# A change to a kernel

A Trainium2 kernel in raw Bass. Each change is traced through the code before it is run; then its result is given, and at the end why.

## The inputs

From the reference program:

~~~python
kernel_name = 'mk_adaln_d1_jaxref_r8_98fe88'
~~~

The reference program's inputs, by name, type and shape:

~~~text
L0_attn_x: float32 [4, 512, 256]
L0_attn_Wq: float32 [256, 256]
L0_attn_Wk: float32 [64, 256]
L0_attn_Wv: float32 [64, 256]
L0_attn_Wo: float32 [256, 256]
L0_ffn_router_w: float32 [8, 256]
L0_ffn_gate_w: float32 [8, 512, 256]
L0_ffn_up_w: float32 [8, 512, 256]
L0_ffn_down_w: float32 [8, 256, 512]
L0_c: float32 [4, 256]
L0_wmod: float32 [256, 1536]
~~~

## The kernel

This version passes the check below. Parts that the changes do not touch are left out, as marked.

~~~python
from contextlib import ExitStack
import concourse.bass as bass
import concourse.mybir as mybir
F32 = mybir.dt.float32
F32R = mybir.dt.float32r
BF16 = mybir.dt.bfloat16
F16 = mybir.dt.float16
I32 = mybir.dt.int32
ALU = mybir.AluOpType
ACT = mybir.ActivationFunctionType
AX = mybir.AxisListType
P = 128
# ... lines 13 to 17 left out
SHIFT_A, SCALE_A, GATE_A, SHIFT_B, SCALE_B, GATE_B = range(6)
def adaln_block(nc, x, wqT, wkT, wvT, woT, routerT, gateT, upT, downT, cT, wmod, out):
    B, N, C = x.shape
    KC = C // P
    TT = N // P
    NT = B * TT
    T = B * N
    KV = wkT.shape[1]
    QKV = C + 2 * KV
    D = 16
    H = C // D
    G = KV // D
    R = H // G
    HG = H + G
# ... lines 32 to 39 stand in the diff
    S = 2
    TSLOTS = T // P
    ITEMS = E * TSLOTS // S
    ROW = C + E + C
    RING = 4
    SW = S * P
    GATE_ROW, SHIFT_ROW, SCALE_ROW = 0, 2 * B, 3 * B
    ctx = ExitStack()
    with ctx:
# ... lines 49 to 52 left out
        def sb(name, shape, dt=F32):
            return ctx.enter_context(nc.sbuf_tensor(name, shape, dt))
        def att(name, shape, dt=F32):
            return attention_only.enter_context(nc.sbuf_tensor(name, shape, dt))
        def sem(name):
            return ctx.enter_context(nc.semaphore(name))
        def sems(names):
            return [sem(n) for n in names.split()]
        x_all = sb("x_all", [P, NT, C])
        logits = sb("logits", [P, NT, E])
# ... lines 63 to 69 stand in the diff
        ones_b = sb("ones_b", [P, P], BF16)
        slot_row = sb("slot_row", [P, P, NT], F16)
        slot_tile = sb("slot_tile", [P, TSLOTS, NT, E], F16)
# ... lines 73 to 77 left out
        rt_before = sb("rt_before", [P, NT, E])
        keep = sb("keep", [P, NT, E])
        keep_b = sb("keep_b", [P, NT, E], BF16)
# ... lines 81 to 88 stand in the diff
        w_r = att("w_r", [P, KC, E])
        mod_cols = att("mod_cols", [P, 2, KC, B])
        silu_c = att("silu_c", [P, KC, B])
        silu_t = att("silu_t", [P, KC, B])
        stats1 = att("stats1", [P, NT, 6])
        mean_var1 = att("mean_var1", [P, NT, 2])
        var_eps1 = att("var_eps1", [P, NT])
        rstd1 = att("rstd1", [P, NT])
# ... lines 97 to 99 left out
        rstd = att("rstd", [P, TT])
        idle_v = att("idle_v", [P, 1])
        xhat = att("xhat", [P, TT, C])
        h_nat = att("h_nat", [P, TT, C])
        hT = att("hT", [P, KC, N])
        mods = att("mods", [P, 2, KC])
        qkv = att("qkv", [P, TT, QKV])
        squares = att("squares", [P, QKV])
# ... lines 108 to 120 stand in the diff
        prod = att("prod", [P, TT, R, D])
        dots = att("dots", [P, TT, R])
        y_nat = att("y_nat", [P, TT, C])
        attention_only.close()
# ... lines 125 to 147 left out
        sel = sb("sel", [P, RING, S, 1 + E + C])
        silu_g = sb("silu_g", [P, 2, 2 * SW])
        a_full = sb("a_full", [P, 2, 2 * SW])
        a_hi = sb("a_hi", [P, KI, SW], F32R)
        a_lo = sb("a_lo", [P, KI, SW], F32R)
        y_sel = sb("y_sel", [P, S, C])
# ... lines 154 to 171 stand in the diff
         h_done, h_out, h_turned, hT2_done, logit_ps, logit_done) = sems(
            "yT2_ps yT2_done o_ps o_gated x2_done idle_v_done bn_done ln_stats ln_eps ln_rstd xhat2_done h_scaled "
            "h_done h_out h_turned hT2_done logit_ps logit_done")
        token_ready, rt_step, rt_exp, rt_kept, w_out, rank_ps, one_done, lists_ps, idx_ready, meta_ready = sems(
            "token_ready rt_step rt_exp rt_kept w_out rank_ps one_done lists_ps idx_ready meta_ready")
        (w_rounded, w_ready, gate_ps, up_ps, silu_ready, a_ready, a_rounded, a_split, down_ps, turned, sel_hi, sel_lo,
         w_copied, first_listed, in_listed, out_listed, gathered, scattered, y_ready) = sems(
            "w_rounded w_ready gate_ps up_ps silu_ready a_ready a_rounded a_split down_ps turned sel_hi sel_lo "
# ... lines 180 to 182 left out
        ROUTE_STEPS = 12
        NCONST = 6
        FREE = 2
# ... lines 186 to 198 left out
        def walk_items(eng, body, between):
            with eng.Fori(0, E // 2) as e2:
                for half in range(2):
# ... lines 202 to 208 left out
                    with eng.If(n > 3):
                        with eng.Fori(3, TSLOTS // S) as i:
                            with eng.If(n > i):
                                body(e, e2, False, before + i, half)
        GATES = 64
        @block.sync
        def _(sp):
            sp.sem_inc(h_out, 16)
            sp.dma_start(silu_c[:, :, :], cT.rearrange("(k p) b -> p k b", p=P)).then_inc(c_in, 16)
# ... lines 218 to 226 stand in the diff
                             x[b].rearrange("(t p) c -> p t c", p=P)).then_inc(x_in, 16)
            def load_weights(e, apart=False):
                for n in range(3):
                    if n and apart:
                        sp.wait_ge(w_loaded[n - 1], 16 * (e + 1))
                    sp.dma_start(w_in[n][:, :].rearrange("p (k n) -> p k n", k=w_src[n].shape[2]),
                                 w_src[n][e]).then_inc(w_loaded[n], 16)
            load_weights(0)
            sp.wait_ge(row_copied, 2)
            sp.dma_start(mod_table[:, :], mod_small[0:B, :]).then_inc(mod_out, 16)
            sp.wait_ge(mod_out, 16)
            for n, m in enumerate((GATE_A, GATE_B, SHIFT_B, SCALE_B)):
                a = (m - GATE_A) * C
                sp.dma_start(mod_rows[:, n * B:(n + 1) * B, :], mod_table[:, a:a + C].rearrange(
                    "(o b) c -> o b c", o=1).broadcast_to([P, B, C])).then_inc(mod_in, 16)
            with sp.Fori(0, B) as b:
                sp.wait_ge(h_done, (b + 1) * TT)
# ... lines 244 to 247 left out
            sp.wait_ge(rt_kept, 4)
            sp.dma_start(h_rows[0:T, C:C + E].rearrange("(t p) e -> p t e", p=P), moe_w[:, :, :]).then_inc(w_out, 16)
            with sp.Fori(1, E) as e:
                sp.wait_ge(w_ready, e * 3)
                load_weights(e, apart=True)
            sp.wait_ge(meta_ready, 1)
            items = sp.value_load(meta[0:1, 2, E - 1:E], min_val=E, max_val=ITEMS)
            sp.wait_ge(x2_out, 16 * B)
            sp.wait_ge(scattered, GATES + 32 * items)
            sp.sem_inc(all_landed, 1)
            sp.wait_ge(all_landed, 1)
        @block.gpsimd
# ... lines 260 to 281 stand in the diff
                               pattern=[[1, P]], channel_multiplier=-1).then_inc(consts, 1)
            pool.memset(ones_b[:, :], 1.0).then_inc(consts, 1)
            small = dict(allow_small_or_imprecise_dtypes=True)
            pool.iota(slot_row[:, :, :], [[1, P], [0, NT]], base=0, channel_multiplier=0, **small).then_inc(consts, 1)
            pool.iota(slot_tile[:, :, :, :], [[1, TSLOTS], [0, NT], [0, E]], base=0, channel_multiplier=0,
                      **small).then_inc(consts, 1)
            pool.iota(token[:, :, :], [[P, NT], [0, E]], base=0, channel_multiplier=1, **small).then_inc(consts, 1)
            pool.wait_ge(consts, NCONST)
# ... lines 290 to 297 stand in the diff
                               mod_rows[:, B + b:B + b + 1, :].broadcast_to([P, TT, C])).then_inc(scattered, 16)
            for b in range(B - 2, B):
                root(b)
# ... lines 301 to 348 left out
        def _(act):
            for freed, n in ((hT_done, 1), (hT2_done, 2 * KC), (probs_done, 2), (silu_ready, FREE)):
                act.sem_inc(freed, n)
            act.wait_ge(c_in, 16)
            act.activation(silu_t[:, :, :], silu_c[:, :, :], ACT.Exp, scale=-1.0).then_inc(silu_step, 1)
            def round_weights(e, half):
                for n in range(3):
                    act.wait_ge(w_loaded[n], e * 16 + 16)
                    act.copy(w_hi[half][n][:, :], w_in[n][:, :]).then_inc(w_rounded, 1)
            def scale_x(n):
                act.wait_ge(logit_ps, n + 1)
                act.wait_ge(mods_done, n + 1)
                for k in range(KC):
                    act.wait_ge(xT_ps, n * KC + k + 1)
                    act.activation(hT[:, k, :], psM[:, k, :], ACT.Identity, bias=mods[:, 0, k:k + 1],
                                   scale=mods[:, 1, k:k + 1]).then_inc(hT_done, 1)
            def take_qkv(n, tiles):
# ... lines 366 to 386 stand in the diff
                    act.wait_ge(yT2_ps, p * KC + k + 1 + KC)
                    act.copy(hT[:, k, :], psM[:, k, :]).then_inc(yT2_done, 1)
            def take_h(p, nth):
# ... lines 390 to 405 stand in the diff
                        act.wait_ge(scores, b * UNITS + 2 * gk + pair + 1)
                        if pair == 0:
                            act.wait_ge(pv_done, b * TT * G + gk + 1)
                        act.activation(probs[:, gk % 4, 2 * pair:2 * pair + 2, :], psS[:, pair, :, :], ACT.Exp,
                                       scale=ATT_SCALE).then_inc(probs_done, 1)
                    if begin:
                        if gk == 1:
                            scale_x(b + 1)
                        elif gk == 3:
# ... lines 415 to 422 stand in the diff
                        if gk == 5:
                            take_y(b - 1)
                        elif gk == 13:
                            take_h(b - 1, 0)
# ... lines 427 to 432 stand in the diff
                act.wait_ge(rt_step, ROUTE_STEPS * n + 2)
                act.activation(rt_p[:, a:z, :], rt_p[:, a:z, :], ACT.Exp).then_inc(rt_exp, 1)
            attention(act, body)
# ... lines 436 to 440 left out
            def round_input(m):
                act.wait_ge(turned, m + 1)
                act.copy(hs_hi[:, :, :].rearrange("p k t -> p (k t)"), psM[:, 0, :]).then_inc(sel_hi, 1)
            def gate(m, h):
                act.wait_ge(gate_ps, 2 * m + h + 1)
                act.wait_ge(a_ready, 2 * m + h - 1 + FREE)
                act.activation(silu_g[:, h, :], psS[:, 0, h, :], ACT.Silu).then_inc(silu_ready, 1)
            def round_hidden(m, h):
                act.wait_ge(a_ready, 2 * m + h + 1 + FREE)
                act.wait_ge(down_ps, 2 * m + h - 1 + FREE)
                act.copy(a_hi[:, 2 * h:2 * h + 2, :].rearrange("p i t -> p (i t)"), a_full[:, h, :]).then_inc(a_rounded, 1)
# ... lines 452 to 458 left out
            def between_experts(e, e2, half, before):
                if half == 0:
                    act.wait_ge(down_ps, 2 * before + FREE)
                    round_weights(e + 1, 1)
                else:
                    with act.If(e2 < E // 2 - 1):
                        act.wait_ge(down_ps, 2 * before + FREE)
# ... lines 466 to 470 left out
        def _(dve):
            for freed, n in ((v_done, 1), (lo_done, 1), (y_sb, 2), (yn_done, G), (idle_v_done, 1), (logit_done, 2), (a_ready, FREE),
                             (a_split, FREE), (y_ready, 1)):
                dve.sem_inc(freed, n)
# ... lines 475 to 479 left out
            dve.tensor_tensor(silu_c[:, :, :], silu_c[:, :, :], silu_t[:, :, :], ALU.mult).then_inc(silu_step, 1)
# ... lines 481 to 496 left out
            def modulate_gates(n, size, sign):
                g = mod_rows[:, n * B:(n + 1) * B, :]
                dve.tensor_scalar(size, g, -1.0, GATE_LEAST, ALU.mult, ALU.max).then_inc(gate_step, 1)
                dve.tensor_scalar(sign, g, 0.0, 2.0, ALU.is_ge, ALU.mult).then_inc(gate_step, 1)
# ... lines 501 to 503 left out
                dve.scalar_tensor_tensor(out=g, in0=sign, scalar=1.0, in1=size,
                                         op0=ALU.subtract, op1=ALU.mult).then_inc(modr_done, 1)
            def reciprocal_roots(b):
                dve.tensor_scalar(norms[:, :, 0:HG], norms[:, :, 0:HG], 1.0 / D, RMS_EPS,
                                  ALU.mult, ALU.add).then_inc(newton_step, 1)
                dve.tensor_scalar(norms[:, :, HG:ALLH], norms[:, :, HG:ALLH], L2_EPS_SQUARED, None,
                                  ALU.max).then_inc(newton_step, 1)
                z, y, t = (norms[:, :, :].rearrange("p t h -> p (t h)"), rnorm[:, :, :].rearrange("p t h -> p (t h)"),
                           newton[:, :])
                at = b * 13 + 2
                dve.wait_ge(newton_step, at)
                dve.tensor_scalar(t.bitcast(I32), z.bitcast(I32), 1, None, ALU.logical_shift_right).then_inc(newton_step, 1)
                dve.wait_ge(newton_step, at + 1)
                dve.tensor_scalar(y.bitcast(I32), t.bitcast(I32), -1.0, float(0x5f3759df), ALU.mult,
                                  ALU.add).then_inc(newton_step, 1)
                for step in range(3):
                    dve.wait_ge(newton_step, at + 3 * step + 2)
                    dve.tensor_tensor(t, y, y, ALU.mult).then_inc(newton_step, 1)
                    dve.wait_ge(newton_step, at + 3 * step + 3)
                    dve.scalar_tensor_tensor(out=t, in0=t, scalar=-0.5, in1=z, op0=ALU.mult, op1=ALU.mult).then_inc(newton_step, 1)
                    dve.wait_ge(newton_step, at + 3 * step + 4)
                    dve.scalar_tensor_tensor(out=y, in0=t, scalar=1.5, in1=y, op0=ALU.add, op1=ALU.mult).then_inc(newton_step, 1)
                dve.wait_ge(newton_step, at + 11)
            def normalise_x(n):
# ... lines 528 to 530 left out
                for tt in range(TT):
                    dve.tensor_scalar(xhat[:, tt, :], x_tile(n, tt),
                                      mean_var1[:, bass.ds(n * TT + tt, 1), 0:1].rearrange("p a b -> p (a b)"),
                                      rstd1[:, bass.ds(n * TT + tt, 1)], ALU.subtract, ALU.mult).then_inc(xhat_done, 1)
            def square_sums(n):
                for tt in range(TT):
                    dve.wait_ge(qkv_sb, n * TT + tt + 1)
                    dve.tensor_tensor(squares[:, :], qkv[:, tt, :], qkv[:, tt, :], ALU.mult).then_inc(squared, 1)
                    dve.wait_ge(squared, n * TT + tt + 1)
                    dve.tensor_reduce(norms[:, tt, :], squares[:, :].rearrange("p (h d) -> p h d", d=D), AX.X,
                                      ALU.add).then_inc(sq_sum, 1)
                    dve.wait_ge(sq_sum, n * TT + tt + 1)
            def split_heads(n, parity, tt):
                m = n * TT + tt
# ... lines 545 to 577 stand in the diff
            def finish_y(b, parity, g):
                m = b * G + g
                dve.wait_ge(yback_ps, m + 1)
                back = psM[:, g % 2, :].rearrange("p (t r w) -> p t r w", t=TT, r=R)
                dve.reciprocal(rden[:, :, :], back[:, :, :, D]).then_inc(rden_done, 1)
                dve.wait_ge(rden_done, m + 1)
                dve.tensor_tensor(yn[:, :, :, :], back[:, :, :, 0:D],
# ... lines 585 to 599 stand in the diff
                                  yn[:, :, :, :], prod[:, :, :, :], ALU.subtract).then_inc(y_done, 1)
            def add_attention(p):
                ga = mod_rows[:, bass.ds(p, 1), :].rearrange("p o c -> p (o c)")
                dve.wait_ge(h_out, 16 * p + 16)
                for tt in range(TT):
                    dve.wait_ge(o_ps, 2 * p + tt // 2 + 1)
                    dve.tensor_tensor(h_nat[:, tt, :], psM[:, tt // 2, (tt % 2) * C:(tt % 2 + 1) * C], ga,
                                      ALU.mult).then_inc(o_gated, 1)
# ... lines 608 to 620 left out
            def normalise_h(p, begin):
# ... lines 622 to 624 left out
                for tt in range(TT):
                    dve.tensor_scalar(xhat[:, tt, :], x_tile(p, tt), mean_var[:, tt, 0:1], rstd[:, tt:tt + 1],
                                      ALU.subtract, ALU.mult).then_inc(xhat2_done, 1)
            def experts_input(p):
                scale_row, shift_row = (mod_rows[:, bass.ds(at + p, 1), :].rearrange("p o c -> p (o c)")
                                        for at in (SCALE_ROW, SHIFT_ROW))
                for tt in range(TT):
                    dve.wait_ge(xhat2_done, p * TT + tt + 1)
                    dve.tensor_tensor(xhat[:, tt, :], xhat[:, tt, :], scale_row, ALU.mult).then_inc(h_scaled, 1)
# ... lines 634 to 636 left out
            def take_logits(p):
                dve.wait_ge(logit_ps, p + 1 + 3)
                dve.tensor_copy(logits[:, bass.ds(p * TT, TT), :],
                                psM[:, 1, 0:TT * E].rearrange("p (t e) -> p t e", e=E)).then_inc(logit_done, 1)
# ... lines 641 to 643 left out
            for n in range(2):
                dve.tensor_scalar(mod_cols[:, n, :, :], psM[:, 0, n * KC * B:(n + 1) * KC * B].rearrange(
                    "p (k b) -> p k b", b=B), float(n % 2), None, ALU.add).then_inc(modc_done, 1)
            dve.wait_ge(modc_done, 2)
            dve.wait_ge(ln1_rstd, 1)
# ... lines 649 to 654 stand in the diff
            split_heads(0, 0, 2)
            take_q(0, 0, 1)
            split_heads(0, 0, 3)
# ... lines 658 to 660 left out
            take_q(0, 0, 2)
            take_q(0, 0, 3)
            take_k(0, 0, 1)
            dve.wait_ge(ln1_rstd, 2)
            def body(b, parity, begin, end):
                if begin:
                    normalise_x(b + 1)
                if end:
# ... lines 669 to 675 stand in the diff
                if begin:
                    square_sums(b + 1)
                take_sums(b, 0)
                if begin:
                    reciprocal_roots(b + 1)
                    split_heads(b + 1, 1 - parity, 0)
                finish_y(b, parity, 0)
# ... lines 683 to 718 left out
            def choose_experts(n):
                a, z = ((0, NT - TT), (NT - TT, NT))[n]
                at, tiles = ROUTE_STEPS * n, z - a
# ... lines 722 to 766 left out
            at = [2 * ROUTE_STEPS]
# ... lines 768 to 773 left out
            tiles = psM[:, 1, 0:NT * E].rearrange("p (t e) -> p t e", e=E)
# ... lines 775 to 837 left out
            def split_input(m):
                dve.wait_ge(sel_hi, m + 1)
                dve.tensor_tensor(hs_lo[:, :, :].rearrange("p k t -> p (k t)"), psM[:, 0, :],
                                  hs_hi[:, :, :].rearrange("p k t -> p (k t)").bitcast(F32), ALU.subtract).then_inc(sel_lo, 1)
# ... lines 842 to 845 left out
            def product(m, h):
                dve.wait_ge(silu_ready, 2 * m + h + 1 + FREE)
                dve.wait_ge(up_ps, 2 * m + h + 1)
                dve.wait_ge(a_split, 2 * m + h - 1 + FREE)
                dve.tensor_tensor(a_full[:, h, :], psS[:, 1, h, :], silu_g[:, h, :], ALU.mult).then_inc(a_ready, 1)
            def split_hidden(m, h):
                dve.wait_ge(a_ready, 2 * m + h + 1 + FREE)
                dve.wait_ge(a_rounded, 2 * m + h + 1)
                dve.tensor_tensor(a_lo[:, 2 * h:2 * h + 2, :].rearrange("p i t -> p (i t)"), a_full[:, h, :],
                                  a_hi[:, 2 * h:2 * h + 2, :].rearrange("p i t -> p (i t)").bitcast(F32),
                                  ALU.subtract).then_inc(a_split, 1)
            def output(e1, m):
                dve.wait_ge(down_ps, 2 * m + 2 + FREE)
# ... lines 859 to 884 left out
            split_input(0)
            walk_items(dve, body, between_experts)
            items = dve.value_load(meta[0:1, 2, E - 1:E], min_val=E, max_val=ITEMS)
# ... lines 888 to 894 stand in the diff
            for n, m in enumerate((SHIFT_A, SCALE_A)):
                for k in range(KC):
                    for j in range(KC):
                        mm = pe.matmul(psM[:, 0, (n * KC + k) * B:(n * KC + k + 1) * B],
                                       w_mod[:, j, m * C + k * P:m * C + (k + 1) * P], silu_c[:, j, :],
                                       start=j == 0, stop=j == KC - 1)
            mm.then_inc(modc_ps, 1)
            def turn_x(n, first):
                pe.wait_ge(xhat_done, (n + 1) * TT)
                if not first:
                    pe.wait_ge(hT2_done, n * KC)
                    pe.wait_ge(yn_done, (n - 1) * G + G - 1)
                    pe.wait_ge(trk_done, 2 * n)
                    pe.wait_ge(tr_done, n * TT)
                    pe.wait_ge(logit_done, n)
                for k in range(KC):
                    for tt in range(TT):
                        mm = pe.transpose(psM[:, k, tt * P:(tt + 1) * P], xhat[:, tt, k * P:(k + 1) * P], ident[:, :])
                    mm.then_inc(xT_ps, 1)
            def project_qkv(n, first, pair):
                if pair == 0:
                    pe.wait_ge(hT_done, (n + 1) * KC + 1)
                    if not first:
                        pe.wait_ge(yn_done, n * G)
                else:
                    pe.wait_ge(qkv_sb, n * TT + 2)
                for tt in (2 * pair, 2 * pair + 1):
                    for k in range(KC):
                        mm = pe.matmul(psM[:, tt % 2, 0:QKV], hT[:, k, tt * P:(tt + 1) * P], w_qkv[:, k, :],
                                       start=k == 0, stop=k == KC - 1)
# ... lines 925 to 932 stand in the diff
                        pe.wait_ge(o_gated, (n - 1) * TT)
                    elif not first:
                        pe.wait_ge(yn_done, (n - 1) * G + 1 + G)
                elif tt == 2:
                    pe.wait_ge(trk_done, 2 * n + 1)
                    pe.wait_ge(tr_done, n * TT + tt)
                    if not first:
                        pe.wait_ge(yn_done, (n - 1) * G + 2 + G)
                else:
# ... lines 942 to 958 stand in the diff
                g, kt = gk // TT, gk % TT
                if u < 2:
                    pe.wait_ge(trq_done, (b + 1) * TT)
                    pe.wait_ge(tr_done, (b + 1) * TT)
# ... lines 963 to 970 stand in the diff
                if g == 0:
                    if begin:
                        pe.wait_ge(qkv_sb, (b + 2) * TT)
                    if end:
                        pe.wait_ge(yT2_done, b * KC)
                elif g == G - 1:
# ... lines 977 to 979 left out
                else:
                    if begin and g == 1:
                        pe.wait_ge(tr_done, (b + 1) * TT + 2)
                    if begin and g == 2:
                        pe.wait_ge(trk_done, 2 * (b + 1) + 2)
                    if end:
                        pe.wait_ge(o_gated, b * TT)
                for tt in range(TT):
                    mm = pe.transpose(psM[:, g % 2, tt * P:(tt + 1) * P], yT[:, g % 2, tt * P:(tt + 1) * P],
                                      ident[:, :])
                mm.then_inc(yback_ps, 1)
            def turn_outputs(p, begin):
                pe.wait_ge(y_done, (p + 1) * G)
# ... lines 993 to 995 left out
                for k in range(KC):
                    for tt in range(TT):
                        mm = pe.transpose(psM[:, k, tt * P:(tt + 1) * P], y_nat[:, tt, k * P:(k + 1) * P], ident[:, :])
                    mm.then_inc(yT2_ps, 1)
            def project_outputs(p, within):
                pe.wait_ge(yT2_done, (p + 1) * KC)
                if within:
                    pe.wait_ge(yn_done, (p + 1) * G + 1 + G)
                for tt in range(TT):
                    for k in range(KC):
                        mm = pe.matmul(psM[:, tt // 2, (tt % 2) * C:(tt % 2 + 1) * C], hT[:, k, tt * P:(tt + 1) * P],
                                       w_o[:, k, :], start=k == 0, stop=k == KC - 1)
                    if tt % 2:
                        mm.then_inc(o_ps, 1)
            def turn_h(p, nth, begin, within):
                k = KC - 1 - nth
                pe.wait_ge(h_done, (p + 1) * TT)
                if nth == 0 and begin:
                    pe.wait_ge(tr_done, (p + 3) * TT)
                elif within:
                    pe.wait_ge(yn_done, (p + 1) * G + 2 + nth + G)
                for tt in range(TT):
                    mm = pe.transpose(psM[:, k, tt * P:(tt + 1) * P], h_nat[:, tt, k * P:(k + 1) * P], ident[:, :])
                mm.then_inc(h_turned, 1)
            def route(p):
                pe.wait_ge(hT2_done, (p + 3) * KC)
                for tt in range(TT):
                    for k in range(KC):
# ... lines 1024 to 1033 stand in the diff
            for n in range(2):
                at = (GATE_A + 2 * n) * C
                for j in range(KC):
                    mm = pe.matmul(psY[0:B, n, 0:2 * C], silu_c[:, j, :], w_mod[:, j, at:at + 2 * C],
                                   start=j == 0, stop=j == KC - 1)
                mm.then_inc(modr_ps, 1)
            for pair in range(2):
# ... lines 1041 to 1047 stand in the diff
            pe.wait_ge(row_copied, 2)
            def body(b, parity, begin, end):
                pe.wait_ge(v_done, 2 * (b + 1) * TT + 1)
                for gk in range(G * TT):
                    g, kt = gk // TT, gk % TT
                    if gk + 1 < G * TT:
                        score(b, parity, 2 * gk + 2)
                        score(b, parity, 2 * gk + 3)
                    elif begin:
                        score(b + 1, 1 - parity, 0)
                        score(b + 1, 1 - parity, 1)
                    if kt == 0:
# ... lines 1060 to 1066 stand in the diff
                        if gk == 0:
                            turn_x(b + 1, False)
                        elif gk in (2, 3):
                            project_qkv(b + 1, False, gk - 2)
                        elif gk in (7, 8, 10, 11):
                            turn_q(b + 1, False, end, {7: 0, 8: 1, 10: 2, 11: 3}[gk])
                        elif gk in (9, 12):
# ... lines 1074 to 1098 left out
            pe.matmul(psM[:, 1, 0:NT * E], ones_b[:, :], kept, start=True, stop=True).then_inc(rank_ps, 1)
            pe.wait_ge(y_sb, B * G + 2)
            pe.wait_ge(probs_done, B * UNITS + 2)
            for e in range(E):
                pe.wait_ge(one_done, e + 1)
                for tt in range(NT):
                    mm = pe.matmul(psY[:, 0, e * TSLOTS:(e + 1) * TSLOTS], one_row[:, e % 2, :, tt],
                                   one_tile[:, :, tt, e], start=tt == 0, stop=tt == NT - 1)
                mm.then_inc(lists_ps, 1)
            def turn(m):
                pe.wait_ge(gathered, 32 * (m + 1))
                for k in range(KC):
                    for j in range(S):
                        mm = pe.transpose(psM[:, 0, k * SW + j * P:k * SW + (j + 1) * P], h_sel[:, j, k * P:(k + 1) * P],
                                          ident[:, :])
                mm.then_inc(turned, 1)
            def gate_up(m, half, h):
                for part, (ps, ready, used) in enumerate(((psS[:, 0, h, :], gate_ps, silu_ready),
                                                          (psS[:, 1, h, :], up_ps, a_ready))):
                    pe.wait_ge(used, 2 * m + h - 1 + FREE)
                    for i in range(2):
                        at = 0
                        for k in range(KC):
                            cols = slice(k * I + (2 * h + i) * P, k * I + (2 * h + i + 1) * P)
                            hi, lo = w_hi[half][part][:, cols], w_lo[half][part][:, cols]
                            for w, v in ((hi, hs_hi), (hi, hs_lo), (lo, hs_hi)):
                                mm = pe.matmul(ps[:, i * SW:(i + 1) * SW], w, v[:, k, :], start=at == 0, stop=at == 3 * KC - 1)
                                at += 1
                    mm.then_inc(ready, 1)
            def down(m, half, h):
# ... lines 1129 to 1131 left out
                for j in range(S):
                    tok = slice(j * P, (j + 1) * P)
                    for i in (2 * h, 2 * h + 1):
                        hi, lo = (w[half][2][:, i * C:(i + 1) * C] for w in (w_hi, w_lo))
                        for n, (v, w) in enumerate(((a_hi, hi), (a_hi, lo), (a_lo, hi))):
                            mm = pe.matmul(psY[:, j, 0:C], v[:, i, tok], w, start=i == 0 and n == 0, stop=i == KI - 1 and n == 2)
# ... lines 1138 to 1172 left out
~~~

## The check

Each version is built for the chip and then run in the instruction-level simulator with its race detector on. The run must end, and the outputs must be finite and agree with the reference within bounds. A version can fail by a data race, a semaphore race, a deadlock, NaN or inf, wrong values, a read of memory that it has not written, or a refusal by the build. The simulator fills memory that was never written with NaN and refuses most reads of bytes that still belong to an earlier tile. The race detector takes semaphore waits and drains, with what follows from them, as order. Queue order serves between TensorE's matmuls and transposes, except in the row-tile case below; on another engine it does not order a compute instruction's write after an earlier compute instruction's read, whatever the distance. It also counts as data races, when nothing orders them, two engines on one PSUM bank and 32-partition quadrant, reads included; two matmuls from different row tiles of one tiling mode into one bank and quadrant; and two Pool instructions in which different Q7 cores both read or both write the same 16 partitions, the cores being counted from each operand's start partition. A wait on an engine's compute instruction covers its earlier compute instructions. Most reads of SBUF or PSUM bytes last written under another tensor's name are refused, padding included.

## Change 1, to the kernel above

~~~diff
--- before.py
+++ after.py
@@ -32,8 +32,10 @@
     ALLH = H + 2 * G
     E, _, I = gateT.shape
     KI = I // P
-    TERMS = 6
-    QW = TERMS * D
+    PARTS = 4
+    HALF = P // 2
+    PAIRS = H // 2
+    GP = G // 2
     ATT_SCALE = float(D) ** -0.5
     UNITS = G * TT * 2
     YROWS = 32
@@ -63,7 +65,6 @@
         moe_w = sb("moe_w", [P, NT, E])
         mod_rows = sb("mod_rows", [P, 4 * B, C])
         ident = sb("ident", [P, P])
-        ident_b = sb("ident_b", [P, P], BF16)
         minus_half = sb("minus_half", [P, NT])
         tie = sb("tie", [P, E, E])
         earlier = sb("earlier", [P, P], BF16)
@@ -81,8 +82,10 @@
         w_in = [sb(f"w_in{n}", [P, I * KC]) for n in range(3)]
         setup_only = ctx.enter_context(ExitStack())
         w_mod = setup_only.enter_context(nc.sbuf_tensor("w_mod", [P, KC, 6 * C], F32))
-        mod_small = setup_only.enter_context(nc.sbuf_tensor("mod_small", [P, 4 * C], F32))
         setup_only.close()
+        heads_only = ctx.enter_context(ExitStack())
+        parted = heads_only.enter_context(nc.sbuf_tensor("parted", [P, TT, HG, PARTS, D], F32))
+        heads_only.close()
         w_hi, w_lo = ([[sb(f"{part}0_{n}", [P, I * KC], F32R) for n in range(3)]] for part in ("w_hi", "w_lo"))
         w_qkv = att("w_qkv", [P, KC, QKV])
         w_o = att("w_o", [P, KC, C])
@@ -108,13 +111,14 @@
         norms = att("norms", [P, TT, ALLH])
         rnorm = att("rnorm", [P, TT, ALLH])
         newton = att("newton", [P, TT * ALLH])
-        q6 = att("q6", [P, 2, H, TERMS, D], BF16)
-        k6 = att("k6", [P, TT, G, TERMS, D], BF16)
         vn = att("vn", [P, 2, TT, G, D])
         v_aug = att("v_aug", [P, 2, TT, G, YROWS])
-        qT = att("qT", [QW, 2, H, N], BF16)
-        kT = att("kT", [QW, 2, G, N], BF16)
+        qT = att("qT", [P, 2, PAIRS, N], F32R)
+        kT = att("kT", [P, 2, GP, N], F32R)
         probs = att("probs", [P, 4, R, N])
+        flat = probs[:, :, :, :].rearrange("p b r n -> p b (r n)")
+        w_raw = flat[:, 0, 0:KC * QKV].rearrange("p (k n) -> p k n", k=KC)
+        mod_small = flat[:, 3, 0:4 * C]
         yT = att("yT", [P, 2, N])
         rden = att("rden", [P, TT, R])
         yn = att("yn", [P, TT, R, D])
@@ -154,18 +158,16 @@
         psS = ctx.enter_context(nc.psum_tensor("psS", [P, 2, 2, 512], F32))
         psY = ctx.enter_context(nc.psum_tensor("psY", [P, 2, 512], F32))
         psM = ctx.enter_context(nc.psum_tensor("psM", [P, 2, 512], F32))
-        psM_b = psM[:, :, :].bitcast(BF16)
         c_in, wmod_in, wmod_rest_in, wattn_in, wrest_in, x0_in, x_in, x2_out, all_landed = sems(
             "c_in wmod_in wmod_rest_in wattn_in wrest_in x0_in x_in x2_out all_landed")
         w_loaded = [sem(f"w_loaded{n}") for n in range(3)]
         zeroed, ident_done, v_ones, consts, silu_step, modc_ps, modc_done, modr_ps, row_copied, mod_out, mod_in, gate_step, modr_done = sems(
             "zeroed ident_done v_ones consts silu_step modc_ps modc_done modr_ps row_copied mod_out mod_in gate_step modr_done")
         (bn1_done, ln1_stats, ln1_eps, ln1_rstd, mods_done, xhat_done, xT_ps, hT_done, qkv_ps, qkv_sb, squared, sq_sum,
-         newton_step, v_done, hi_done, rest_done, mid_done, lo_done, parts_done, q_turned, k_turned, trq_done, tr_done,
+         newton_step, v_done, w_ordered, normed, hi_done, lo_done, parts_done, q_turned, k_turned, trq_done, tr_done,
          trk_done) = sems(
             "bn1_done ln1_stats ln1_eps ln1_rstd mods_done xhat_done xT_ps hT_done qkv_ps qkv_sb squared sq_sum "
-            "newton_step v_done hi_done rest_done mid_done lo_done parts_done q_turned k_turned trq_done tr_done "
-            "trk_done")
+            "newton_step v_done w_ordered normed hi_done lo_done parts_done q_turned k_turned trq_done tr_done trk_done")
         (scores, probs_done, pv_done, y_sb, yback_ps, rden_done, yn_done, prod_done, dots_done, along_done, y_done) = sems(
             "scores probs_done pv_done y_sb yback_ps rden_done yn_done prod_done dots_done along_done y_done")
         (yT2_ps, yT2_done, o_ps, o_gated, x2_done, idle_v_done, bn_done, ln_stats, ln_eps, ln_rstd, xhat2_done, h_scaled,
@@ -218,9 +220,13 @@
             sp.dma_start(x_all[:, 0:TT, :], x[0].rearrange("(t p) c -> p t c", p=P)).then_inc(x0_in, 16)
             sp.dma_start(w_mod[:, :, 0:2 * C], wmod[:, 0:2 * C].rearrange("(k p) n -> p k n", p=P)).then_inc(wmod_in, 16)
             for w, (a, z) in ((wqT, (0, C)), (wkT, (C, C + KV)), (wvT, (C + KV, QKV))):
-                sp.dma_start(w_qkv[:, :, a:z], w.rearrange("(k p) n -> p k n", p=P)).then_inc(wattn_in, 16)
+                sp.dma_start(w_raw[:, :, a:z], w.rearrange("(k p) n -> p k n", p=P)).then_inc(wattn_in, 16)
             sp.dma_start(w_mod[:, :, 2 * C:], wmod[:, 2 * C:].rearrange("(k p) n -> p k n", p=P)).then_inc(wmod_rest_in, 16)
-            sp.dma_start(w_o[:, :, :], woT.rearrange("(k p) n -> p k n", p=P)).then_inc(wrest_in, 16)
+            w_rows = woT.rearrange("(j k r d) n -> j r d k n", j=2, k=KC, d=D)
+            for r in range(R):
+                for j in range(2):
+                    at = (2 * r + j) * D
+                    sp.dma_start(w_o[at:at + D, :, :], w_rows[j, r]).then_inc(wrest_in, 16)
             sp.dma_start(w_r[:, :, :], routerT.rearrange("(k p) n -> p k n", p=P)).then_inc(wrest_in, 16)
             for b in range(1, B):
                 sp.dma_start(x_all[:, b * TT:(b + 1) * TT, :],
@@ -260,22 +266,29 @@
         def _(pool):
             pool.sem_inc(out_listed, 1)
             pool.memset(minus_half[:, :], -0.5).then_inc(zeroed, 1)
-            for m in (ident, ident_b):
-                pool.memset(m[:, :], 0.0).then_inc(zeroed, 1)
-            pool.wait_ge(zeroed, 3)
-            for m in (ident, ident_b):
-                pool.affine_select(out=m[:, :], in_=m[:, :], compare_op=ALU.not_equal, fill=1.0, base=0,
-                                   pattern=[[-1, P]], channel_multiplier=1).then_inc(ident_done, 1)
+            pool.memset(ident[:, :], 0.0).then_inc(zeroed, 1)
+            pool.wait_ge(zeroed, 2)
+            pool.affine_select(out=ident[:, :], in_=ident[:, :], compare_op=ALU.not_equal, fill=1.0, base=0,
+                               pattern=[[-1, P]], channel_multiplier=1).then_inc(ident_done, 1)
             pool.wait_ge(ln1_eps, 1)
             pool.tensor_tensor(rstd1[:, 0:TT], var_eps1[:, 0:TT], minus_half[:, 0:TT], ALU.pow).then_inc(ln1_rstd, 1)
             pool.memset(v_aug[:, :, :, :, D:YROWS], 0.0).then_inc(zeroed, 1)
-            pool.wait_ge(zeroed, 4)
+            pool.wait_ge(zeroed, 3)
             pool.memset(v_aug[:, :, :, :, D:D + 1], 1.0).then_inc(v_ones, 1)
+            def double_parts(n, tt):
+                m = n * TT + tt
+                q, k = parted[:, tt, 0:H, :, :], parted[:, tt, H:HG, :, :]
+                pool.wait_ge(lo_done, m + 1 + 1)
+                pool.tensor_copy(q[:, :, 1:3, :], q[:, :, 0:4:3, :]).then_inc(parts_done, 1)
+                pool.tensor_copy(k[:, :, 1, :], k[:, :, 3, :]).then_inc(parts_done, 1)
+                pool.tensor_copy(k[:, :, 2, :], k[:, :, 0, :]).then_inc(parts_done, 1)
+            for tt in range(TT):
+                double_parts(0, tt)
             pool.wait_ge(ln1_eps, 2)
             pool.tensor_tensor(rstd1[:, TT:], var_eps1[:, TT:], minus_half[:, 0:NT - TT], ALU.pow).then_inc(ln1_rstd, 1)
             for m in (tie, earlier):
                 pool.memset(m[:, :], 1.0).then_inc(zeroed, 1)
-            pool.wait_ge(zeroed, 6)
+            pool.wait_ge(zeroed, 5)
             pool.affine_select(out=tie[:, :, :], in_=tie[:, :, :], compare_op=ALU.is_gt, fill=0.0, base=0,
                                pattern=[[1, E], [-1, E]], channel_multiplier=0).then_inc(consts, 1)
             pool.affine_select(out=earlier[:, :], in_=earlier[:, :], compare_op=ALU.is_gt, fill=0.0, base=0,
@@ -290,8 +303,13 @@
             def root(b):
                 pool.wait_ge(ln_eps, b + 1)
                 pool.tensor_tensor(rstd[:, :], var_eps[:, :], minus_half[:, 0:TT], ALU.pow).then_inc(ln_rstd, 1)
-            for b in range(B - 2):
-                root(b)
+            for b in range(B - 1):
+                double_parts(b + 1, 0)
+                double_parts(b + 1, 1)
+                if b:
+                    root(b - 1)
+                double_parts(b + 1, 2)
+                double_parts(b + 1, 3)
             pool.wait_ge(modr_done, 3)
             for b in range(B):
                 pool.dma_start(h_rows[b * N:(b + 1) * N, C + E:ROW].rearrange("(t p) c -> p t c", p=P),
@@ -366,21 +384,21 @@
                 for tt in tiles:
                     act.wait_ge(qkv_ps, n * TT + tt + 1)
                     if tt == 0:
-                        act.wait_ge(lo_done, 2 * n * TT + 1)
+                        act.wait_ge(lo_done, n * TT + 1)
                         act.wait_ge(v_done, 2 * n * TT + 1)
                     act.copy(qkv[:, tt, :], psM[:, tt % 2, 0:QKV]).then_inc(qkv_sb, 1)
-            def repeat_parts(n, tt):
-                act.wait_ge(hi_done, n * TT + tt + 1)
-                act.wait_ge(mid_done, 2 * (n * TT + tt) + 2)
-                q, k = q6[:, tt % 2, :, :, :], k6[:, tt, :, :, :]
-                act.copy(q[:, :, 2:5:2, :], q[:, :, 0:1, :].broadcast_to([P, H, 2, D])).then_inc(parts_done, 1)
-                act.copy(q[:, :, 3, :], q[:, :, 1, :]).then_inc(parts_done, 1)
-                act.copy(k[:, :, 3:6:2, :], k[:, :, 0:1, :].broadcast_to([P, G, 2, D])).then_inc(parts_done, 1)
-                act.copy(k[:, :, 2, :], k[:, :, 1, :]).then_inc(parts_done, 1)
+            def order_weights():
+                act.wait_ge(wattn_in, 48)
+                for a, heads in ((0, H), (C, G), (C + KV, G)):
+                    for j in range(2):
+                        mine = w_qkv[:, :, a:a + heads * D].rearrange("p k (b j d) -> p k b j d", j=2, d=D)[:, :, :, j, :]
+                        of = a + j * heads // 2 * D
+                        act.copy(mine, w_raw[:, :, of:of + heads // 2 * D].rearrange("p k (b d) -> p k b d", d=D)
+                                 ).then_inc(w_ordered, 1)
             def take_q(n, parity, tt):
-                act.wait_ge(q_turned, 2 * (n * TT + tt) + 2 + 4)
-                act.copy(qT[:, parity, 8:16, tt * P:(tt + 1) * P],
-                         psM_b[0:QW, 1, :].rearrange("p (h t) -> p h t", h=8)).then_inc(tr_done, 1)
+                act.wait_ge(q_turned, 2 * (n * TT + tt) + 2 + 2 * TT)
+                act.copy(qT[:, parity, R:2 * R, tt * P:(tt + 1) * P],
+                         psM[:, 1, :].rearrange("p (h t) -> p h t", h=R)).then_inc(tr_done, 1)
             def take_y(p):
                 act.wait_ge(logit_ps, p + 3)
                 for k in range(KC):
@@ -390,16 +408,14 @@
                 k = KC - 1 - nth
                 act.wait_ge(h_turned, p * KC + nth + 1)
                 act.copy(hT[:, k, :], psM[:, k, :]).then_inc(hT2_done, 1)
+            order_weights()
             scale_x(0)
             take_qkv(0, range(TT))
             for j in range(2):
                 act.wait_ge(modr_ps, j + 1)
                 act.copy(mod_small[0:B, 2 * C * j:2 * C * (j + 1)], psY[0:B, j, 0:2 * C]).then_inc(row_copied, 1)
-            for tiles in ((0, 1), (2, 3)):
-                for tt in tiles:
-                    repeat_parts(0, tt)
-                for tt in tiles:
-                    take_q(0, 0, tt)
+            for tt in range(TT):
+                take_q(0, 0, tt)
             def body(b, parity, begin, end):
                 for gk in range(G * TT):
                     for pair in range(2):
@@ -415,8 +431,6 @@
                             take_qkv(b + 1, (0, 1))
                         elif gk == 4:
                             take_qkv(b + 1, (2, 3))
-                        elif gk in (6, 7, 9, 10):
-                            repeat_parts(b + 1, {6: 0, 7: 1, 9: 2, 10: 3}[gk])
                         if gk in (8, 9, 11, 12):
                             take_q(b + 1, 1 - parity, {8: 0, 9: 1, 11: 2, 12: 3}[gk])
                     if end:
@@ -427,6 +441,8 @@
                         elif gk == 15:
                             take_h(b - 1, 1)
                     if not begin and gk == 8:
+                        act.wait_ge(q_turned, 2 * B * TT + 2 * TT)
+                        act.wait_ge(k_turned, 2 * B + 2)
                         round_weights(0, 0)
             def exp_of_logits(n):
                 a, z = ((0, NT - TT), (NT - TT, NT))[n]
@@ -545,33 +561,25 @@
                 rn = rnorm[:, tt, :].rearrange("p (h o) -> p h o", o=1)
                 v = qkv[:, tt, HG * D:].rearrange("p (h d) -> p h d", d=D)
                 qk = qkv[:, tt, 0:HG * D].rearrange("p (h d) -> p h d", d=D)
-                q, k = q6[:, tt % 2, :, :, :], k6[:, tt, :, :, :]
+                hi, lo = parted[:, tt, :, 0, :], parted[:, tt, :, 3, :]
                 dve.wait_ge(q_turned, 2 * m + 2)
                 dve.wait_ge(k_turned, 2 * n + tt // 2 + 1)
-                dve.tensor_tensor(qk, qk, rn[:, 0:HG, :].broadcast_to([P, HG, D]), ALU.mult).then_inc(rest_done, 1)
+                dve.tensor_tensor(qk, qk, rn[:, 0:HG, :].broadcast_to([P, HG, D]), ALU.mult).then_inc(normed, 1)
                 dve.tensor_tensor(vn[:, parity, tt, :, :], v, rn[:, HG:, :].broadcast_to([P, G, D]),
                                   ALU.mult).then_inc(v_done, 1)
                 dve.tensor_copy(v_aug[:, parity, tt, :, 0:D], v).then_inc(v_done, 1)
-                dve.wait_ge(rest_done, 3 * m + 1)
-                dve.tensor_copy(q[:, :, 0, :], qk[:, 0:H, :]).then_inc(hi_done, 1)
-                dve.tensor_copy(k[:, :, 0, :], qk[:, H:, :]).then_inc(hi_done, 1)
-                dve.wait_ge(hi_done, 2 * m + 2)
-                dve.tensor_tensor(qk[:, 0:H, :], qk[:, 0:H, :], q[:, :, 0, :], ALU.subtract).then_inc(rest_done, 1)
-                dve.tensor_tensor(qk[:, H:, :], qk[:, H:, :], k[:, :, 0, :], ALU.subtract).then_inc(rest_done, 1)
-                dve.wait_ge(rest_done, 3 * m + 3)
-                dve.tensor_copy(q[:, :, 1, :], qk[:, 0:H, :]).then_inc(mid_done, 1)
-                dve.tensor_copy(k[:, :, 1, :], qk[:, H:, :]).then_inc(mid_done, 1)
-                dve.wait_ge(mid_done, 2 * m + 2)
-                dve.tensor_tensor(q[:, :, 5, :], qk[:, 0:H, :], q[:, :, 1, :], ALU.subtract).then_inc(lo_done, 1)
-                dve.tensor_tensor(k[:, :, 4, :], qk[:, H:, :], k[:, :, 1, :], ALU.subtract).then_inc(lo_done, 1)
+                dve.wait_ge(normed, m + 1)
+                dve.tensor_copy(hi.bitcast(F32R), qk).then_inc(hi_done, 1)
+                dve.wait_ge(hi_done, m + 1)
+                dve.tensor_tensor(lo.bitcast(F32R), qk, hi, ALU.subtract).then_inc(lo_done, 1)
             def take_q(n, parity, tt):
-                dve.wait_ge(q_turned, 2 * (n * TT + tt) + 1 + 4)
-                dve.tensor_copy(qT[:, parity, 0:8, tt * P:(tt + 1) * P],
-                                psM_b[0:QW, 0, :].rearrange("p (h t) -> p h t", h=8)).then_inc(trq_done, 1)
+                dve.wait_ge(q_turned, 2 * (n * TT + tt) + 1 + 2 * TT)
+                dve.tensor_copy(qT[:, parity, 0:R, tt * P:(tt + 1) * P],
+                                psM[:, 0, :].rearrange("p (h t) -> p h t", h=R)).then_inc(trq_done, 1)
             def take_k(n, parity, pair):
                 dve.wait_ge(k_turned, 2 * n + pair + 1 + 2)
                 dve.tensor_copy(kT[:, parity, :, 2 * pair * P:2 * (pair + 1) * P],
-                                psM_b[0:QW, 0, :].rearrange("p (h t) -> p h t", h=G)).then_inc(trk_done, 1)
+                                psM[:, 0, :].rearrange("p (h t) -> p h t", h=GP)).then_inc(trk_done, 1)
             def take_sums(b, g):
                 dve.wait_ge(pv_done, b * TT * G + (g + 1) * TT + 4)
                 dve.tensor_copy(yT[:, g % 2, :], psY[:, g % 2, :]).then_inc(y_sb, 1)
@@ -585,15 +593,19 @@
                                   rden[:, :, :].rearrange("p t (r o) -> p t r o", o=1).broadcast_to([P, TT, R, D]),
                                   ALU.mult).then_inc(yn_done, 1)
                 dve.wait_ge(yn_done, m + 1 + G)
-                vb = vn[:, parity, :, g:g + 1, :].broadcast_to([P, TT, R, D])
-                dve.tensor_tensor(prod[:, :, :, :], yn[:, :, :, :], vb, ALU.mult).then_inc(prod_done, 1)
+                first = 2 * (g // 2)
+                vb = vn[:, parity, :, first:first + 2, :].rearrange("p t (o j) d -> p t o (j d)", o=1)
+                pairs = lambda a: a.rearrange("p t (q j) d -> p t q (j d)", j=2)
+                dve.tensor_tensor(pairs(prod[:, :, :, :]), pairs(yn[:, :, :, :]), vb.broadcast_to([P, TT, 2, 2 * D]),
+                                  ALU.mult).then_inc(prod_done, 1)
                 dve.wait_ge(prod_done, m + 1)
                 dve.tensor_reduce(dots[:, :, :], prod[:, :, :, :], AX.X, ALU.add).then_inc(dots_done, 1)
                 dve.wait_ge(dots_done, m + 1)
-                dve.tensor_tensor(prod[:, :, :, :], vb,
-                                  dots[:, :, :].rearrange("p t (r o) -> p t r o", o=1).broadcast_to([P, TT, R, D]),
-                                  ALU.mult).then_inc(along_done, 1)
-                dve.wait_ge(along_done, m + 1)
+                for q in range(2):
+                    dve.tensor_tensor(prod[:, :, 2 * q:2 * q + 2, :], vn[:, parity, :, first:first + 2, :],
+                                      dots[:, :, 2 * q:2 * q + 2].rearrange("p t (j o) -> p t j o", o=1).broadcast_to(
+                                          [P, TT, 2, D]), ALU.mult).then_inc(along_done, 1)
+                dve.wait_ge(along_done, 2 * m + 2)
                 if g == 0:
                     dve.wait_ge(yT2_ps, (b + 1) * KC)
                 dve.tensor_tensor(y_nat[:, :, g * R * D:(g + 1) * R * D].rearrange("p t (r d) -> p t r d", d=D),
@@ -649,6 +661,7 @@
             normalise_x(0)
             square_sums(0)
             reciprocal_roots(0)
+            dve.wait_ge(modr_ps, 2)
             split_heads(0, 0, 0)
             split_heads(0, 0, 1)
             take_q(0, 0, 0)
@@ -669,7 +682,7 @@
                     take_sums(b - 1, G - 1)
                     finish_y(b - 1, 1 - parity, G - 1)
                 if not begin:
-                    dve.wait_ge(lo_done, 2 * B * TT + 1)
+                    dve.wait_ge(lo_done, B * TT + 1)
                     dve.wait_ge(v_done, 2 * B * TT + 1)
                     dve.wait_ge(xT_ps, B * KC)
                     modulate_gates(1, qkv[:, :, 0:C], xhat[:, :, :])
@@ -888,7 +901,7 @@
             output(E, items - 1)
         @block.tensor
         def _(pe):
-            for freed, n in ((q_turned, 4), (k_turned, 2), (pv_done, 4), (yT2_ps, KC), (logit_ps, 3), (down_ps, FREE)):
+            for freed, n in ((q_turned, 2 * TT), (k_turned, 2), (pv_done, 4), (yT2_ps, KC), (logit_ps, 3), (down_ps, FREE)):
                 pe.sem_inc(freed, n)
             pe.wait_ge(wmod_in, 16)
             pe.wait_ge(silu_step, 4)
@@ -925,8 +938,7 @@
                     mm.then_inc(qkv_ps, 1)
             def turn_q(n, first, end, tt):
                 m = n * TT + tt
-                pe.wait_ge(parts_done, 4 * (m + 1))
-                pe.wait_ge(lo_done, 2 * (m + 1) + 1)
+                pe.wait_ge(parts_done, 3 * (m + 1))
                 if tt == 0:
                     pe.wait_ge(qkv_sb, (n + 1) * TT)
                     if end:
@@ -942,17 +954,18 @@
                     pe.wait_ge(trq_done, n * TT + tt)
                     pe.wait_ge(tr_done, n * TT + tt)
                 for half in range(2):
-                    for j in range(H // 2):
-                        mm = pe.transpose(psM_b[0:QW, half, j * P:(j + 1) * P],
-                                          q6[:, tt % 2, half * H // 2 + j, :, :].rearrange("p a d -> p (a d)"), ident_b[:, :])
+                    for r in range(R):
+                        at = 2 * (half * R + r)
+                        mm = pe.transpose(psM[:, half, r * P:(r + 1) * P],
+                                          parted[:, tt, at:at + 2, :, :].rearrange("p j s d -> p (j s d)"), ident[:, :])
                     mm.then_inc(q_turned, 1)
             def turn_k(n, pair):
                 pe.wait_ge(trq_done, n * TT + 2 * pair + 2)
                 for tt in (2 * pair, 2 * pair + 1):
-                    for j in range(G):
-                        at = (2 * j + tt % 2) * P
-                        mm = pe.transpose(psM_b[0:QW, 0, at:at + P], k6[:, tt, j, :, :].rearrange("p a d -> p (a d)"),
-                                          ident_b[:, :])
+                    for half in range(GP):
+                        at, of = (2 * half + tt % 2) * P, H + 2 * half
+                        mm = pe.transpose(psM[:, 0, at:at + P],
+                                          parted[:, tt, of:of + 2, :, :].rearrange("p j s d -> p (j s d)"), ident[:, :])
                 mm.then_inc(k_turned, 1)
             def score(b, parity, u):
                 gk, pair = u // 2, u % 2
@@ -963,8 +976,9 @@
                     pe.wait_ge(trk_done, 2 * (b + 1))
                 pe.wait_ge(probs_done, b * UNITS + u + 1)
                 for j in range(2):
-                    mm = pe.matmul(psS[:, u % 2, j, :], kT[:, parity, g, kt * P:(kt + 1) * P],
-                                   qT[:, parity, g * R + 2 * pair + j, :], start=True, stop=True)
+                    rows = slice(j * HALF, (j + 1) * HALF)
+                    mm = pe.matmul(psS[:, u % 2, j, :], kT[rows, parity, g // 2, kt * P:(kt + 1) * P],
+                                   qT[rows, parity, 2 * g + pair, :], start=True, stop=True)
                 mm.then_inc(scores, 1)
             def turn_y(b, g, begin, end):
                 pe.wait_ge(y_sb, b * G + g + 1 + 2)
@@ -1024,10 +1038,10 @@
                         mm = pe.matmul(psM[:, 1, tt * E:(tt + 1) * E], hT[:, k, tt * P:(tt + 1) * P], w_r[:, k, :],
                                        start=k == 0, stop=k == KC - 1)
                 mm.then_inc(logit_ps, 1)
-            pe.wait_ge(ident_done, 2)
+            pe.wait_ge(ident_done, 1)
             pe.wait_ge(modc_done, 2)
             turn_x(0, True)
-            pe.wait_ge(wattn_in, 48)
+            pe.wait_ge(w_ordered, 6)
             project_qkv(0, True, 0)
             project_qkv(0, True, 1)
             pe.wait_ge(wmod_rest_in, 16)
@@ -1041,7 +1055,7 @@
                 turn_q(0, True, False, 2 * pair)
                 turn_q(0, True, False, 2 * pair + 1)
                 turn_k(0, pair)
-            pe.wait_ge(wrest_in, 32)
+            pe.wait_ge(wrest_in, 16 * (2 * R + 1))
             pe.wait_ge(v_ones, 1)
             score(0, 0, 0)
             score(0, 0, 1)
@@ -1060,7 +1074,7 @@
                         pe.wait_ge(y_sb, b * G + g + 1)
                     pe.wait_ge(probs_done, b * UNITS + 2 * gk + 2 + 2)
                     for r in range(R):
-                        mm = pe.matmul(psY[r * YROWS:(r + 1) * YROWS, g % 2, :], v_aug[:, parity, kt, g, :],
+                        mm = pe.matmul(psY[r * YROWS:(r + 1) * YROWS, g % 2, :], v_aug[:, parity, kt, 2 * (g // 2) + r % 2, :],
                                        probs[:, gk % 4, r, :], start=kt == 0, stop=kt == TT - 1)
                     mm.then_inc(pv_done, 1)
                     if begin:
~~~

### Trace

1. Hunks in order.
 - Constants: `PARTS`, `HALF`, `PAIRS`, `GP` replace `TERMS`, `QW`.
 - `ident_b` goes; `mod_small` leaves the setup stack; `parted` takes the space of `w_mod`, ahead of `w_hi`/`w_lo`.
 - `q6`, `k6` go; `qT`, `kT` become F32R with 128 partitions; `w_raw` and `mod_small` become views of `probs`.
 - `psM_b` goes; `w_ordered`, `normed` replace `rest_done`, `mid_done`.
 - SP: `w_raw` loads; `w_o` in eight DMAs.
 - Pool: one identity, `zeroed` counts 2, 3, 5; `double_parts`, interleaved with `root`.
 - ACT: `order_weights`, no `repeat_parts`, new `take_q`, two waits before `round_weights(0, 0)`.
 - DVE: two-part split, new `take_q`/`take_k`, paired heads in `finish_y`, a `modr_ps` wait, `lo_done` count.
 - PE: `q_turned` seed, `turn_q`, `turn_k`, `score` on 64-row halves, `v_aug` index, wait counts.

2. Shapes. `R * YROWS` fills 128, so R=4; `psM` halves held 8 of H heads, so H=16, C=256, KC=2, G=4, HG=20, QKV=384; N=512 and TT=4. `down` walks i over 0..3, so I=512. `qT` was 2·16·512·2 = 32768 B and is now 2·8·512·4 = 32768 B; `kT` stays at 8192 B. `parted` is 4·20·4·16·4 = 20480 B. `w_hi0` and `w_lo0` take 6·4096 = 24576 B over the same base, so `parted` stays inside that area and does not reach `w_qkv`. Nothing printed grows the peak.

3. Does `parted` collide with `w_mod`? The last `w_mod` readers are the two `psY` matmul groups that increment `modr_ps`. `dve.wait_ge(modr_ps, 2)` stands before `split_heads(0, 0, 0)`. Pool writes `parted` only after `lo_done`, hence later. PE reaches those matmuls with no wait on a split, so the new wait closes without a cycle.

4. Does `parted` collide with `w_hi`? `q_turned` starts at 8 and gains 2 per tile, reaching 2·B·TT+8; `k_turned` starts at 2 and gains 2 per batch, reaching 2B+2. ACT waits for exactly those before `round_weights(0, 0)`. PE's transposes waited on `parts_done`, which covers Pool. All users of `parted` are finished. The `w_lo` writer's wait is in a left-out part.

5. Is each part written before it is turned? DVE writes part 0 (hi) and part 3 (lo) for all 20 heads. Pool copies `q[:, :, 0:4:3, :]` (parts 0, 3) into 1:3, giving q = hi, hi, lo, lo; k = hi, lo, hi, lo. The dot product gives all four products. Pool waits `lo_done` for m+2: seed 1 plus m+1 splits. Three increments per tile match `3 * (m + 1)`. The three Pool copies do not read one another's output, and all start at partition 0, so each Q7 core stays on its own partitions.

6. Reuse of `parted[:, tt]`. `q_turned` ≥ 2m+2 with seed 8 means tiles through m-4 are turned, the previous user of that slot. For m=0 it is 2 against 8. For m=4 it is 10: tile 0 has been turned. `k_turned` ≥ 2n+tt//2+1 with seed 2 needs the same pair of batch n-1. The consumers wait 2m+1+8 and 2m+2+8. Closed.

7. DVE chain inside `split_heads`: `normed` m+1, then hi, then `hi_done` m+1, then lo. `qkv` is overwritten only after `lo_done` ≥ n·TT+1 and `v_done`; with n=1 that is 5, all four splits. The last-batch wait B·TT+1 is consistent.

8. Head order. `order_weights` puts original head b+8j at place 2b+j, and K/V group b+2j at 2b+j. A query's original group is b//4+2j, so its K lies in pair b//4, half j. `score` uses q pair 2g+pair and K pair g//2, rows j·64; (2g+pair)//4 = g//2. `probs` index r = 2·pair+j, and `v_aug` index 2(g//2)+r%2 agrees. Output chunk k, place 2r+j is original head 8j+4k+r; `w_rows` with "(j k r d)" loads that row at partition (2r+j)·16. Values agree.

9. `finish_y`: `vb` covers heads first..first+1 and repeats over q; r = 2q+j takes v of j. Two `along_done` increments per call match 2m+2. `prod` is overwritten after `dots_done`. The next call writes `prod` after its `yn_done` wait, which covers the earlier subtraction. Closed.

10. PSUM and row tiles. `score` issues rows 0:64 and 64:128, two row tiles. They write `psS[:, u % 2, 0, :]` and `psS[:, u % 2, 1, :]`, each 512 fp32, a whole bank; the Trainium skill's PSUM page forbids different row tiles in one bank at once, and here the banks differ. Reuse of a bank waits on `probs_done`. Both operands of each matmul start at the same partition, and 512 output columns are one bank. `qT`/`kT` are written as F32R by copies. `turn_q` puts 4·128 fp32 in each `psM` bank, full as before, under the same bank-wide waits.

11. `w_raw` in `probs` slot 0. ACT reads it, increments `w_ordered` to 6, PE waits 6, projects, and later `scores` releases the first Exp into slot 0. That chain orders ACT's write after its own reads. `wattn_in` 48 is the sum of three DMAs. `wrest_in` 16·(2·4+1) = 144 is eight plus one.

12. `mod_small` in `probs` slot 3. ACT writes it, SP reads it by DMA after `row_copied`, and ACT's Exp overwrites it at b=0, gk=3. Does anything put that Exp after the DMA's read? PE's `row_copied` wait does not cover the DMA. SP waits `mod_out` before the `mod_in` DMAs, so a `mod_in` wait on DVE before the last `take_k(0, 0, 1)` would order it through `trk_done`, `score`, `scores`. The three lines before `take_q(0, 0, 2)` are left out, and so is the place of the first `modulate_gates`. `take_k(0, 0, 0)` must be among them, since `turn_q` of tile 2 waits for `trk_done`; the others fit the gate work. Not decided by print; no fault shown.

13. Pool order and deadlock. At batch 0 Pool needs lo of tiles 0..3; DVE's `take_q` needs only earlier tiles' parts. `zeroed` counts 2, 3, 5 match the memsets. In the loop, `root(b - 1)` stands between tiles 1 and 2 of batch b+1; DVE must produce `ln_eps` before it needs tile 2's parts. That part of `body` is left out. Roots 0..B-3 are in the loop, B-2 and B-1 after the gates, so each runs once.

14. Weighing: every printed count, index and overlap closes. The riskiest new access is the Exp into `probs` slot 3 over `mod_small`, ordered if DVE's `mod_in` wait precedes `take_k(0, 0, 1)`; second is Pool's order around `root`. `dve.wait_ge(modr_ps, 2)` and the two ACT waits close the `parted` overlaps. The forecast is a pass.

Verdict before the run: it passes the check (chance of passing: 75 in 100).

### Result

The version failed with a data race.

~~~text
RaceCondition: Single-core race (core 0)
WRITE(probs) without proper synchronization with prior op READ(probs) that updates mod_out to 16, but this WRITE only waited on mod_out >= 0. The prior op is SDMA packets on HWDGE queue of SP (qSPDynamicHW) engines 0,1,2,3 (#22 on engine 0).
Prior Instruction I-76 :  SP DMACopy wait:S[row_copied]>=2 out=[dt.float32@mod_table_set:[[1024, 4], [1, 1024]]] in=[dt.float32@probs_set+6144:[[8192, 4], [1, 1024]]] queue=qSPDynamicHW mode=Copy oob_is_err=True cce_op=AluOpType.bypass single_packet=False ant_dge_precooked=True  update:S[mod_out]+=16
Current Instruction I-449 : ACT Activation wait:S[pv_done]>=4 out=[dt.float32@probs_set+6144:[[8192, 128], [1, 1024]]] in=[dt.float32@psS_set:[[2048, 128], [1, 1024]], 0, 0.25, 0] func=ActivationFunctionType.Exp  update:S[probs_done]++1
~~~

## Trying a fix

Step 12 named this pair but left its order undecided. I-76 is SP's DMA of `mod_small` into `mod_table`; it raises `mod_out` to 16. I-449 is ACT's Exp at b=0, gk=3, pair 0: its `pv_done` wait is 0+3+1=4, and offset 6144 is 3·2048, slot 3 of `probs`. The change made `mod_small` a view of that slot. `row_copied` says only that ACT wrote the row; PE's wait on it does not cover SP's read, and the message shows that `mod_out` >= 0 is all that reaches the Exp. While `mod_small` stays in slot 3, a repair must put the completed read before that Exp. One ACT wait ahead of `attention` covers it and every later write; the row keeps its place. `w_raw`, in slot 0, is already ordered through `w_ordered`, PE and `scores`.

~~~diff
--- before.py
+++ after.py
@@ -417,4 +417,5 @@
             for tt in range(TT):
                 take_q(0, 0, tt)
+            act.wait_ge(mod_out, 16)
             def body(b, parity, begin, end):
                 for gk in range(G * TT):
~~~

ACT waits for the full 16 of `mod_out` before any Exp, so SP's read of slot 3 has ended. No cycle forms: ACT has already raised `row_copied` to 2, which is all that SP's DMA waits for there. No space or count changes. The remaining risk is a second fault that this early race hid, perhaps in Pool's order around `root` or where `w_lo` overlaps `parted`. A pass is likely. Chance of passing: 82 in 100.

The patched version passed the check.

The run confirms that this wait orders SP's read before the Exps of `attention`; the Exp into `silu_t` stands ahead of the wait and does not write `probs`, so "before any Exp" holds only from `attention` on. The patched version was not run on a chip. It cures the fault and keeps the whole change. The Exps at gk 0 to 2 of batch 0, into other slots, now wait too, though none of them needs the wait. The wait could stand just before the gk = 3, pair 0 Exp; that placement was not run.

## Why change 1 failed

The rule that decides the case is that a DMA's source bytes may be taken as free once its full completion count has arrived; the Trainium skill's DMA page says that an intermediate count does not tell which bytes have landed. Before the change `mod_small` was a tensor of its own outside `probs`, so no Exp touched it. A chip can be harmed too: a late read would send exponentials into the modulation rows. Whether that happens there was not tried.

The trace in hindsight. Step 12 found the exact pair and asked the right question, then closed it with "Not decided by print; no fault shown". It supposed a `mod_in` wait on DVE ahead of `take_k(0, 0, 1)`. Such a wait would have carried the count of `mod_out` through SP to the Exp, and the message shows that nothing did.

The printed code gave a reason for doubt. The only printed wait for `mod_out` is SP's own. The diff adds `dve.wait_ge(modr_ps, 2)` for `parted` and two ACT waits for `w_hi`, but none for the move of `mod_small`. In the old layout no Exp had to follow the read of `mod_small`, so no unchanged line had that reason to order the two.

Step 14 then said that "every printed count, index and overlap closes", although step 12 had left this one open. Step 13's question about `root` is settled by the run rather than by the trace: the patched version keeps that order and passes, so it does not hang.

To carry over. When a change moves the source of an outgoing DMA into a buffer that another engine soon rewrites, find the wait on that DMA's completion count ahead of the first rewrite, on the rewriting engine or on one whose progress it waits for; a guessed wait does not close it.
